# A change to a kernel

A Trainium2 kernel in raw Bass. Each change is traced through the code before it is run; then its result is given, and at the end why.

## The inputs

The reference program's inputs, by name, type and shape:

~~~text
x: float32 [2, 512, 1024]
ctx_4096: float32 [2, 1024, 1024]
L0_attn_Wqkv: float32 [1024, 768]
L0_attn_bqkv: float32 [768]
L0_attn_Wo: float32 [256, 1024]
L0_attn_bo: float32 [1024]
L0_xattn_x1_scale: float32 [1]
L0_xattn_x1_zp: float32 [1]
L0_xattn_x2_scale: float32 [1]
L0_xattn_x2_zp: float32 [1]
L0_ffn_c1_w: float32 [16, 1024]
L0_ffn_c2_w: float32 [3584, 16]
L0_ffn_w1: float32 [3584, 1024]
L0_ffn_w2t: float32 [3584, 1024]
~~~

## The kernel

This version passes the check below. Parts that the changes do not touch are left out, as marked.

~~~python
from contextlib import ExitStack
import concourse.bass as bass
from concourse import mybir
P = 128
F32 = mybir.dt.float32
F32R = mybir.dt.float32r
BF16 = mybir.dt.bfloat16
ALU = mybir.AluOpType
ACT = mybir.ActivationFunctionType
AX = mybir.AxisListType
KB = 1024
BANK = 512
# ... lines 13 to 21 left out
    both = lambda kind, a: [(kind, a, 0), (kind, a, 1)]
# ... lines 23 to 61 left out
def nth_chain(rnd, t):
    return next(n for n, (r, first, count) in enumerate(CHAINS) if r == rnd and first <= t < first + count)
def decoder_layer(nc, x_in, xT_in, ctx_in, wqkv, bqk, bv, wo, bo, s1, z1, s2, z2, c1, c2, w1, w2, out):
    D = x_in.shape[2]
    NT = x_in.shape[0]
    NB = 2
    TB = NT // NB
    KD = D // P
    HD = wqkv.shape[3]
    DC = HD // P
# ... lines 72 to 74 left out
    NG = c2.shape[0]
    GH = c2.shape[2]
    GJ = GH // P
    SB = TB * P
    PAIRS = NT // 2
    SCALE = 1.0 / 16.0
    assert (D, NT, HD, GH, SB, HD ** 0.5) == (1024, 8, 256, BANK // 2, BANK, 1 / SCALE)
# ... lines 82 to 89 left out
    x = at("x", 0, [P, NT, D], F32)
# ... lines 91 to 96 left out
    q_hi, q_lo, k_hi, k_lo, v_hi, v_lo = (
        [at(f"{n}{b}", 144 + 24 * b + 4 * i, [P, TB, HD] if n[0] == "v" else [P, DC, SB], F32R) for b in range(NB)]
        for i, n in enumerate(("q_hi", "q_lo", "k_hi", "k_lo", "v_hi", "v_lo")))
    xn = at("xn", 192, [P, 2, D], F32)
    ctx_raw = at("ctx_raw", 48, [P, 2, D], F32)
    ctx_slot = [ctx_raw[:, 0, :], ctx_raw[:, 1, :], xn[:, 0, :], xn[:, 1, :]]
    probs = at("probs", 56, [P, TB, SB], F32)
    q2 = [at("q2_0", 32, [P, KD, D], BF16), at("q2_1", 96, [P, KD, D], BF16)]
    pT_hi = at("pT_hi", 64, [P, TB, SB], F32R)
    pT_lo = at("pT_lo", 72, [P, TB, SB], F32R)
    oT_hi = [at(f"oT_hi{b}", kb, [P, DC, SB], F32R) for b, kb in enumerate((80, 56))]
    oT_lo = [at(f"oT_lo{b}", kb, [P, DC, SB], F32R) for b, kb in enumerate((84, 60))]
    Wo_raw = at("Wo_raw", 88, [P, DC, D], F32)
    Wo_hi = at("Wo_hi", 112, [P, DC, D], F32R)
    Wo_lo = at("Wo_lo", 120, [P, DC, D], F32R)
    q2_sum = [at(f"q2_sum{b}", kb, [P, D], F32R) for b, kb in enumerate((200, 88))]
    spread = at("spread", 152, [P, 2, D], BF16)
    ones_r = at("ones_r", 204, [P, P], F32R)
    corr = at("corr", 128, [P, NB, D], F32)
    q1 = at("q1", 136, [P, 4, D], BF16)
    q1T = at("q1T", 160, [P, 4, KD, P], BF16)
    xn3 = [at(f"xn3_{i}", kb, [P, D], F32) for i, kb in enumerate((112, 116, 144, 148))]
    c1_raw = at("c1_raw", 142, [P, KD, RANK], F32)
    c1_cut = at("c1_cut", 156, [P, KD, SLOTS, RANK], F32R)
    H = KD // 2
    T_hi = {n: at(f"T{n}_hi", 96 + 16 * i, [P, H, SB], F32R) for i, n in enumerate((1, 2, 4))}
    T_lo = {n: at(f"T{n}_lo", 104 + 16 * i, [P, H, SB], F32R) for i, n in enumerate((1, 2, 4))}
    h_hi = at("h_hi", 144, [P, GJ, NT * P], F32R)
    h_lo = at("h_lo", 152, [P, GJ, NT * P], F32R)
    w2_hi = at("w2_hi", 160, [P, GJ, D], F32R)
    w2_lo = at("w2_lo", 168, [P, GJ, D], F32R)
    lo_r11, lo_r12, lo_r21, lo_r22, cut_tmp, lo_A11, lo_S1, slot0, slot1, slot2 = (
        at(n, 176 + 2 * i, [P, H, P], F32R) for i, n in enumerate((
            "lo_r11", "lo_r12", "lo_r21", "lo_r22", "cut_tmp", "lo_A11", "lo_S1", "slot0", "slot1", "slot2")))
    r11, r12, r21, r22, tmp = (at(n, 176 + 2 * i, [P, H, P], F32) for i, n in enumerate((
        "r11", "r12", "r21", "r22", "tmp")))
    raws = (r11, r12, r21, r22)
    T_raw = {n: at(f"T{n}_raw", 104 + 16 * i, [P, H, SB], F32) for i, n in enumerate((1, 2, 4))}
    T_raw[3] = at("T3_raw", 80, [P, H, SB], F32)
    T3_part = at("T3_part", 64, [P, H, SB], F32)
    w2_raw = at("w2_raw", 168, [P, GJ, D], F32)
    sums = at("sums", 144, [P, 2, GJ, NT * P], F32)
    pick = at("pick", 196, [P, NT, GH], BF16)
    pick_pair = at("pick_pair", 196, [P, 2, 2, GH], BF16)
    mask_T = [at("mask_T0", 198, [P, TB, GJ, P], BF16), at("mask_T1", 150, [P, TB, GJ, P], BF16)]
    u_stack = at("u_stack", 200, [P, NT * P], F32R)
    c2_raw = at("c2_raw", 204, [P, GH], F32)
    c2_stack = at("c2_stack", 205, [P, GH], F32R)
    bo_b = at("bo_b", 200, [P, D], F32)
# ... lines 146 to 160 left out
    stats = small("stats", [P, NT, 12], F32)
    sdev = small("sdev", [P, NT], F32)
    mv = small("mv", [P, NT, 2], F32)
    rstd = small("rstd", [P, NT], F32)
    nmr = small("nmr", [P, NT], F32)
# ... lines 166 to 168 left out
    smax = small("smax", [P, NT], F32)
    nbias = small("nbias", [P, NT], F32)
    qmul = small("qmul", [P, NT], F32)
    qadd = small("qadd", [P, NT], F32)
    psum_row = small("psum_row", [P, NT], F32)
    q1_sum = small("q1_sum", [P, NT], F32)
    pinv = small("pinv", [P, NT], F32)
    rowbias = small("rowbias", [P, NT], F32)
    bmax = small("bmax", [P, BANK // BLK], F32)
    cmax = small("cmax", [P, BANK // BLK], F32)
    mean32 = {1: smax, 2: nbias}
    var = {1: bmax, 2: cmax}
    with ExitStack() as ctx:
        banks = ctx.enter_context(nc.psum_tensor("bank", [P, 8 * BANK], F32))
        bank = [banks[:, i * BANK:(i + 1) * BANK] for i in range(8)]
        score_bank = [bank[6], bank[7]]
        rinv, newt, root, rstd_ps, nmr_ps = (score_bank[0][:, i * NT:(i + 1) * NT] for i in range(5))
        row_sum = {rnd: score_bank[0][:, (4 + rnd) * NT:(5 + rnd) * NT] for rnd in (1, 2)}
        u_bank = [bank[nth("U", 0) % RING], bank[U1_BANK]]
# ... lines 188 to 190 left out
        x_loaded = [sem(f"x_loaded{t}") for t in range(NT)]
# ... lines 192 to 201 left out
        stored = sem("stored")
# ... lines 203 to 254 left out
        w2_lo_done = sem("w2_lo_done")
# ... lines 256 to 271 left out
        unit_done = sem("unit_done")
        unit_added = sem("unit_added")
        def job_bank(*job):
            return bank[nth(*job) % RING]
        def job_pair(kind, a):
            n = nth(kind, a, 0) % RING
            assert n % 2 == 0 and nth(kind, a, 1) == nth(kind, a, 0) + 1
            return banks[:, n * BANK:(n + 2) * BANK]
        def token_pair(p, h):
            return (slice(None), slice(4 * h, 4 * h + 4), slice(2 * p * P, 2 * (p + 1) * P))
# ... lines 282 to 285 left out
        def value_halves(b, i):
            first, second = (bank[7], job_bank("V", b, i)) if (b, i) == (0, 0) else 2 * (job_bank("V", b, i),)
            return first[:, 0:HD], second[:, HD:2 * HD]
        NU = 2 * NT
# ... lines 290 to 301 left out
        def tile_order(g):
            first = isinstance(g, int) and g == 0
            return list(range(NT)) if first else list(range(TB, NT)) + list(range(TB))
# ... lines 305 to 310 left out
        def unit_banks(g):
            return FIRST_BANKS if isinstance(g, int) and g == 0 else UNIT_BANKS
        def last_unit_on(g, b):
            return max(p for p in range(NU) if unit_banks(g)[p] == b)
# ... lines 315 to 327 left out
        def _(sp):
            def load_x(*tiles):
                for t in tiles:
                    sp.dma_start(x[:, t, :], x_in[t]).then_inc(x_loaded[t], 16)
            def load_W(i, *halves):
                for h in halves:
                    k = slice(h * KD // 2, (h + 1) * KD // 2)
                    sp.dma_start(W_raw[:, i, k, :], wqkv[i][:, k, :]).then_inc(W_loaded[i][h], 16)
# ... lines 336 to 339 left out
            for dst, src in ((bqk_s[:, :], bqk), (bv_b[:, :], bv.partition_broadcast(P)),
                             (bo_b[:, :], bo.partition_broadcast(P))):
                sp.dma_start(dst, src).then_inc(bias_loaded, 16)
# ... lines 343 to 345 left out
            sp.dma_start(xT_raw[:, :, :], xT_in).then_inc(xT_loaded, 16)
            for i, src in enumerate((s1, z1, s2, z2)):
                sp.dma_start(qp[:, i:i + 1], src.partition_broadcast(P)).then_inc(qp_loaded, 16)
            sp.wait_ge(mm_done, nth("Q", 0, 3) + 1)
            for i in range(NB * KD):
                if i >= 4:
                    sp.wait_ge(q2_done, i - 3)
                sp.dma_start(ctx_slot[i % 4], ctx_in[i]).then_inc(ctx_loaded[i % 4], 16)
            def load_r(g, i):
                r, a = divmod(i, 2)
                sp.dma_start(raws[i][:, :, :].rearrange("p k m -> p (k m)"),
                             w1[g * GJ + r][:, a * BANK:(a + 1) * BANK]).then_inc(r_loaded[i], 16)
            def load_w2(g, j):
                sp.dma_start(w2_raw[:, j, :], w2[g * GJ + j]).then_inc(w2_loaded[j], 16)
            def load_c2(g):
                for i in range(SLOTS):
                    sp.dma_start(c2_raw[RANK * i:RANK * (i + 1), :], c2[g]).then_inc(c2_loaded, 16)
            sp.wait_ge(mm_done, nth("V", 1, 1) + 1)
            sp.dma_start(c1_raw[:, :, :], c1).then_inc(c1_loaded, 16)
            sp.wait_ge(mm_done, nth("O", 1, 1) + 1)
            for i in range(4):
                load_r(0, i)
            for j in range(GJ):
                load_w2(0, j)
            def turn_q1(t):
                if t >= 4:
                    sp.wait_ge(mm_done, nth("XA", t - 4, 1) + 1)
                sp.wait_ge(q1_done, t + 1)
                sp.dma_start_transpose(q1T[:, t % 4, :, :], q1[:, t % 4, :]).then_inc(q1T_loaded[t % 4], 16)
            for t in range(4):
                turn_q1(t)
            sp.wait_ge(mm_done, nth("CB", 1, 1) + 1)
            load_c2(0)
            for t in range(4, NT):
                turn_q1(t)
            sp.wait_ge(c2_done, 1)
            load_c2(1)
            def turn_mask(g, n):
                sp.wait_ge(pick_ready, g * PAIRS + (n + 1))
                sp.sem_inc(turning, 1)
                half = slice(2 * (n % 2), 2 * (n % 2) + 2)
                sp.dma_start_transpose(mask_T[n // 2][:, half, :, :].rearrange("p t r m -> p (t r) m"),
                                       pick_pair[:, n % 2, :, :].rearrange("p t h -> p (t h)")
                                       ).then_inc(mask_loaded[n], 16)
            def next_group(g, last, masks=True):
                sp.wait_ge(hid_done, g * 4 + 4)
                for i in (2, 3, 0, 1):
                    load_r(g + 1, i)
                if not last:
                    sp.wait_ge(c2_done, g + 2)
                    load_c2(g + 2)
                if masks:
                    sp.wait_ge(masked, fast(g + 1, MASKED, -1))
                    turn_mask(g + 1, 0)
                    turn_mask(g + 1, 1)
                sp.wait_ge(unit_done, g * NU + NU)
                for j in range(GJ):
                    load_w2(g + 1, j)
                if masks:
                    turn_mask(g + 1, 2)
                    turn_mask(g + 1, 3)
            for g in range(PLAIN - 1):
                next_group(g, False, masks=False)
            with sp.Fori(PLAIN - 1, NG - 2) as g:
                next_group(g, False)
            next_group(NG - 2, True)
            for p in range(1, NU - 2, 2):
                t = tile_order(NG - 1)[p // 2]
# ... lines 414 to 424 stand in the diff
            pool.wait_ge(ident_zeroed, 1)
            nc.gpsimd.affine_select(out=id_f[:, :], in_=id_f[:, :], compare_op=ALU.not_equal, fill=1.0,
                                    base=0, pattern=[[-1, P]], channel_multiplier=1).then_inc(ident_ready, 1)
            for n, i in enumerate(W_ORDER):
                for h in range(2):
                    if (n, h) == (0, 0):
                        pool.wait_ge(V_hi_done, 1)
                    else:
                        pool.wait_ge(W_hi_done, 2 * n + h)
                    k = slice(h * KD // 2, (h + 1) * KD // 2)
                    nc.gpsimd.tensor_tensor(W_lo[:, i, k, :], W_raw[:, i, k, :], W_hi[:, i, k, :].bitcast(F32),
                                            ALU.subtract).then_inc(W_lo_done, 1)
            pool.wait_ge(bias_loaded, 48)
            def add_bo(*tiles):
                for t in tiles:
                    if t < TB:
                        pool.wait_ge(normed, t + 1)
                    else:
                        pool.wait_ge(mv_done, t + 1)
                    nc.gpsimd.tensor_tensor(x[:, t, :], x[:, t, :], bo_b[:, :], ALU.add).then_inc(bo_added, 1)
            def lo_xT(p):
                for h in range(2):
                    pool.wait_ge(xT_hi_done, 2 * p + h + 1)
                    at_pair = token_pair(p, h)
                    nc.gpsimd.tensor_tensor(xT_lo[1][at_pair], xT_raw[at_pair], xT_hi[1][at_pair].bitcast(F32),
                                            ALU.subtract).then_inc(xT_lo_done, 1)
            add_bo(0, 1, 2, 3)
            lo_xT(0)
            add_bo(4)
            lo_xT(1)
            add_bo(5)
            def add_q2(b, i):
                if i == 1:
                    if b == 0:
                        pool.wait_ge(bo_added, NT)
                    else:
                        pool.wait_ge(Wo_lo_done, 1)
                else:
                    pool.wait_ge(summing, b * (KD - 2) + i - 1)
                pool.wait_ge(q2_done, b * KD + i + 1)
                add = q2_sum[b][:, :].bitcast(F32) if i > 1 else q2[b][:, 0, :]
                nc.gpsimd.tensor_tensor(q2_sum[b][:, :], add, q2[b][:, i, :],
                                        ALU.add).then_inc(q2_summed if i == KD - 1 else summing, 1)
            def cut_Wo():
# ... lines 469 to 471 left out
            def convert_ctx(*tiles):
                for i in tiles:
# ... lines 474 to 476 left out
                    nc.gpsimd.tensor_scalar(q2[i // KD][:, i % KD, :], ctx_slot[i % 4], -(ROUND + CENTRE), 1.0,
                                            ALU.add, ALU.mult).then_inc(q2_done, 1)
# ... lines 479 to 500 left out
            def add_corr(t):
                pool.wait_ge(normed, TB + t + 1)
                pool.wait_ge(bank_free, nth("CB", t // TB, 1) + 1)
                nc.gpsimd.tensor_tensor(x[:, t, :], x[:, t, :], corr[:, t // TB, :], ALU.add).then_inc(corr_added, 1)
            def norm3(t):
# ... lines 506 to 508 left out
                nc.gpsimd.tensor_scalar(xn3[t % 4][:, :], x[:, t, :], rstd[:, t:t + 1], nmr[:, t:t + 1], ALU.mult,
                                        ALU.add).then_inc(normed3, 1)
# ... lines 511 to 513 left out
            def lo_w2(g, j):
                pool.wait_ge(w2_hi_done, g * GJ + (j + 1))
                nc.gpsimd.tensor_tensor(w2_lo[:, j, :], w2_raw[:, j, :], w2_hi[:, j, :].bitcast(F32), ALU.subtract).then_inc(w2_lo_done, 1)
# ... lines 517 to 519 left out
            def T_step(dst, a, b, op, half):
                k = slice(2 * half, 2 * half + 2)
                a, b = (v[:, k, :].bitcast(F32) for v in (a, b))
                nc.gpsimd.tensor_tensor(dst[:, k, :], a, b, op).then_inc(T_summing, 1)
                steps[0] += 1
                pool.wait_ge(T_summing, steps[0])
            def sum_T1(half):
                T_step(T_raw[1], B12[0], B11[0], ALU.subtract, half)
                T_step(T_raw[1], T_raw[1], B12[1], ALU.add, half)
                T_step(T_raw[1], T_raw[1], B11[1], ALU.subtract, half)
            def sum_T2(half):
                T_step(T_raw[2], B22[0], T_raw[1], ALU.subtract, half)
                T_step(T_raw[2], T_raw[2], B22[1], ALU.add, half)
            def sum_T4(half):
                T_step(T_raw[4], B21[0], T_raw[2], ALU.subtract, half)
                T_step(T_raw[4], T_raw[4], B21[1], ALU.add, half)
            def sum_T3(half):
                T_step(T3_part, B22[0], B12[0], ALU.subtract, half)
                T_step(T3_part, T3_part, B22[1], ALU.add, half)
                T_step(T_raw[3], T3_part, B12[1], ALU.subtract, half)
            def lo_T(n, half):
                pool.wait_ge(T_hi_done, 2 * (1, 2, 4, 3).index(n) + half + 1)
                k = slice(2 * half, 2 * half + 2)
# ... lines 543 to 545 left out
            for t in range(NT):
# ... lines 547 to 550 left out
            nc.gpsimd.tensor_scalar(order[:, :], order[:, :], PICK_STEP, 0.0, ALU.mult, ALU.add).then_inc(order_ready, 1)
# ... lines 552 to 555 left out
            for t in range(6, NT):
# ... lines 557 to 560 left out
            pool.wait_ge(mm_done, nth("XA", NT - 1, 1) + 1)
# ... lines 562 to 583 left out
            def combine(g, n, dst, a, b, op):
                nc.gpsimd.tensor_tensor(dst[:, :, :], a[:, :, :], b[:, :, :], op).then_inc(comb_done, 1)
                pool.wait_ge(comb_done, fast(g, 4, n))
            def add_mask(g, dst, part, r, b):
                for n in range(2):
                    pool.wait_ge(mask_loaded[2 * b + n], (g - PLAIN) * 16 + 16)
                nc.gpsimd.tensor_tensor(by_tile(dst), by_tile(part), mask_of(r, b), ALU.add).then_inc(masked, 1)
            with pool.Fori(PLAIN, NG) as g:
                pool.wait_ge(r_loaded[2], g * 16 + 16)
                pool.wait_ge(r_loaded[3], g * 16 + 16)
                combine(g, 0, tmp, r21, r22, ALU.add)
# ... lines 595 to 614 left out
        def _(act):
            def roots(rnd, t):
                n = nth_chain(rnd, t)
                s = slice(t, t + CHAINS[n][2])
# ... lines 619 to 631 left out
            def norm(rnd, t):
# ... lines 633 to 639 left out
                dst = xn[:, t % 2, :]
                mul, add = (qmul, qadd) if rnd == 1 else (rstd, nmr)
                func = ACT.Relu if rnd == 1 else ACT.Identity
                nc.scalar.activation(dst, x[:, t, :], func, bias=add[:, t:t + 1],
# ... lines 644 to 658 left out
            def hi_W(i, h):
                act.wait_ge(W_loaded[i][h], 16)
                k = slice(h * KD // 2, (h + 1) * KD // 2)
                nc.scalar.activation(W_hi[:, i, k, :], W_raw[:, i, k, :], ACT.Copy).then_inc(W_hi_done, 1)
            def hi_Q(b, c):
# ... lines 664 to 666 left out
                dst = (q_hi if c < DC else k_hi)[b]
                nc.scalar.activation(dst[:, c % DC, :], job_bank("Q", b, c)[:, :], ACT.Identity,
                                     bias=bqk_s[:, c:c + 1], scale=1.0).then_inc(hi_done, 1)
            def hi_V(b, i):
# ... lines 671 to 673 left out
                if (b, i) == (0, 0):
                    for s, pv in enumerate(value_halves(0, 0)):
                        last = nc.scalar.activation(v_hi[0][:, s, :], pv, ACT.Copy)
                    last.then_inc(hi_done, 1)
# ... lines 678 to 722 left out
            def hi_w2(g, j):
                act.wait_ge(w2_loaded[j], g * 16 + 16)
                if isinstance(g, int) and g == 0:
                    act.wait_ge(mm_done, nth("XA", NT - 1, 1) + 1)
                nc.scalar.activation(w2_hi[:, j, :], w2_raw[:, j, :], ACT.Copy).then_inc(w2_hi_done, 1)
            def hi_T_sum(n, half):
                act.wait_ge(T_summing, {1: 3, 2: 8, 4: 12, 3: 17}[n] + {1: 3, 2: 2, 4: 2, 3: 3}[n] * half)
                k = slice(2 * half, 2 * half + 2)
                nc.scalar.activation(T_hi[n][:, k, :], T_raw[n][:, k, :], ACT.Copy).then_inc(T_hi_done, 1)
            def copy_p1(g):
                act.wait_ge(prod_done, fast(g, PRODS, 0))
                nc.scalar.activation(p1, bank[0][:, :], ACT.Copy).then_inc(p1_copied, 1)
# ... lines 735 to 740 left out
            def hi_h(g, r, b):
# ... lines 742 to 747 left out
                nc.scalar.activation(h_hi[:, r, b * SB:(b + 1) * SB], bank[c_bank(g, r, b)][:, :],
# ... lines 749 to 865 left out
            plain_hi(0, 3)
            hi_u(0)
            both(hi_T, 2, 6)
            both(hi_T, 2, 7)
            hi_w2(0, 0)
            hi_w2(0, 1)
            hi_u(1)
            hi_h(0, *FIRST_ORDER[0])
            hi_h(0, *FIRST_ORDER[1])
            act.wait_ge(c2_loaded, 2 * 16 * SLOTS)
            act.wait_ge(score_done, PAIRS)
            nc.scalar.activation(c2_stack[:, :], c2_raw[:, :], ACT.Copy).then_inc(c2_hi_done, 1)
            hi_h(0, *FIRST_ORDER[2])
            hi_h(0, *FIRST_ORDER[3])
            for i in range(4):
                plain_hi(1, i)
            both(hi_T_sum, 1)
            both(hi_T_sum, 2)
            both(hi_T_sum, 4)
            hi_w2(1, 0)
            hi_w2(1, 1)
            for c in PLAIN_ORDER:
                hi_h(1, *c)
            both(hi_T_sum, 3)
            with act.Fori(PLAIN, NG) as g:
                act.wait_ge(hid_done, g * 4)
                act.wait_ge(r_loaded[0], g * 16 + 16)
                hi_A(g, 0, r11, slot0)
                act.wait_ge(comb_done, fast(g, 4, 0))
                hi_A(g, 1, tmp, slot1)
                act.wait_ge(comb_done, fast(g, 4, 1))
                hi_A(g, 2, tmp, slot2)
                copy_p1(g)
                act.wait_ge(r_loaded[1], g * 16 + 16)
                hi_A(g, 3, r12, slot0)
                hi_w2(g, 0)
                act.wait_ge(prod_done, fast(g, PRODS, 1))
                act.wait_ge(comb_done, fast(g, 4, 2))
                hi_A(g, 4, r21, slot1)
                hi_w2(g, 1)
                act.wait_ge(prod_done, fast(g, PRODS, 2))
                act.wait_ge(comb_done, fast(g, 4, 3))
                hi_A(g, 5, r11, slot2)
                hi_h(g, 0, 0)
                act.wait_ge(r_loaded[3], g * 16 + 16)
# ... lines 911 to 916 stand in the diff
            def link(ins, off=0):
                chained[0] += 1
                ins.then_inc(vec, 1)
                dve.wait_ge(vec, chained[0] + off)
            def free(ins):
                ins.then_inc(bank_free, 1)
            def stats_of(t, kind=None):
                for n in range(2):
                    if kind:
                        dve.wait_ge(bank_free, nth(kind, t, n) + 1)
                    ins = nc.vector.bn_stats(stats[:, t, 6 * n:6 * n + 6], x[:, t, n * BANK:(n + 1) * BANK])
                link(ins)
                nc.vector.bn_aggr(mv[:, t, :], stats[:, t, :]).then_inc(mv_done, 1)
            def mean_of(rnd, kind, t):
                dve.wait_ge(bank_free, nth(kind, t, 1) + 1)
                nc.vector.tensor_scalar(mean32[rnd][:, t:t + 1], row_sum[rnd][:, t:t + 1], -1.0 / (32 * D), None,
                                        ALU.mult).then_inc(mean_ready, 1)
            def norm_scale(rnd, t):
                n = nth_chain(rnd, t)
                s = slice(t, t + CHAINS[n][2])
                mean, minus, variances = mv[:, s, 0], -1.0, mv[:, s, 1]
                if on_act(rnd, t):
                    mean, minus, variances = mean32[rnd][:, s], 32.0, var[rnd][:, s]
                dve.wait_ge(sdev_ready, n + 1)
                link(nc.vector.reciprocal(rinv[:, s], sdev[:, s]))
                link(nc.vector.scalar_tensor_tensor(newt[:, s], variances, EPS, rinv[:, s], ALU.add, ALU.mult))
                link(nc.vector.scalar_tensor_tensor(root[:, s], sdev[:, s], 0.25, newt[:, s], ALU.mult, ALU.add))
                link(nc.vector.reciprocal(rstd_ps[:, s], root[:, s]))
                if rnd == 1:
                    nc.vector.tensor_scalar(qmul[:, s], rstd_ps[:, s], inv1, None, ALU.mult)
                    link(nc.vector.scalar_tensor_tensor(nmr_ps[:, s], mean, minus, rstd_ps[:, s], ALU.mult, ALU.mult))
                    nc.vector.tensor_scalar(qadd[:, s], nmr_ps[:, s], inv1, qp[:, 1:2], ALU.mult,
                                            ALU.add).then_inc(rstd_ready, 1)
                else:
                    nc.vector.reciprocal(rstd[:, s], root[:, s])
                    nc.vector.scalar_tensor_tensor(nmr[:, s], mean, minus, rstd_ps[:, s], ALU.mult,
                                                   ALU.mult).then_inc(rstd_ready, 1)
            def lo_T(rnd, t, halves=(0, 1)):
                for h in halves:
                    job = ("T1" if rnd == 0 else "T3", t, h)
                    dve.wait_ge(hi_done, nth_hi(*job) + 1)
                    k, m = slice(4 * h, 4 * h + 4), slice((t % TB) * P, (t % TB + 1) * P)
                    free(nc.vector.tensor_tensor(
                        xT_lo[t // TB][:, k, m], job_bank(*job)[:, :].rearrange("p (k m) -> p k m", k=4),
                        xT_hi[t // TB][:, k, m].bitcast(F32), ALU.subtract))
            def norm_xT(p):
# ... lines 963 to 966 left out
                for h in range(2):
                    part = xT_raw[token_pair(p, h)]
                    link(nc.vector.tensor_tensor(part, part, scale, ALU.mult))
                    last = nc.vector.tensor_tensor(part, part, shift, ALU.add)
                    if h == 0:
                        last.then_inc(xT_normed, 1)
                free(last)
            def lo_Q(b, c):
                dve.wait_ge(hi_done, nth_hi("Q", b, c) + 1)
                hi, lo = (q_hi, q_lo) if c < DC else (k_hi, k_lo)
                free(nc.vector.scalar_tensor_tensor(
                    lo[b][:, c % DC, :], job_bank("Q", b, c)[:, :], bqk_s[:, c:c + 1],
                    hi[b][:, c % DC, :].bitcast(F32), ALU.add, ALU.subtract))
            def lo_V(b, i):
                dve.wait_ge(mm_done, nth("V", b, i) + 1)
                if (b, i) == (0, 0):
                    for pv in value_halves(0, 0):
                        last = nc.vector.tensor_tensor(pv, pv, bv_b[:, :], ALU.add)
                    last.then_inc(vbias_added, 1)
                    dve.wait_ge(hi_done, nth_hi("V", 0, 0) + 1)
                    for s, pv in enumerate(value_halves(0, 0)):
                        last = nc.vector.tensor_tensor(v_lo[0][:, s, :], pv, v_hi[0][:, s, :].bitcast(F32), ALU.subtract)
                    free(last)
                    return
                pv = job_bank("V", b, i)[:, :].rearrange("p (t d) -> p t d", t=2)
                nc.vector.tensor_tensor(
                    pv, pv, bv_b[:, :].rearrange("p (o d) -> p o d", o=1).to_broadcast([P, 2, HD]),
                    ALU.add).then_inc(vbias_added, 1)
# ... lines 995 to 1009 left out
            def lo_PT(b, i):
                dve.wait_ge(hi_done, nth_hi("PT", b, i) + 1)
                m = slice(i * P, (i + 1) * P)
# ... lines 1013 to 1019 left out
            def add_WO(t):
                dve.wait_ge(bo_added, t + 1)
                dve.wait_ge(mm_done, nth("WO", t, 1) + 1)
                if on_act(1, t):
                    nc.vector.scalar_tensor_tensor(x[:, t, :], job_pair("WO", t), pinv[:, t:t + 1], x[:, t, :], ALU.mult,
                                                   ALU.add, accum_out=row_sum[1][:, t:t + 1]).then_inc(bank_free, 2)
                    mean_of(1, "WO", t)
                else:
                    nc.vector.scalar_tensor_tensor(x[:, t, :], job_pair("WO", t), pinv[:, t:t + 1], x[:, t, :], ALU.mult,
                                                   ALU.add).then_inc(bank_free, 2)
            def round_ctx(i):
                r = ctx_slot[i % 4]
                dve.wait_ge(ctx_scaled, i + 1)
                nc.vector.tensor_scalar(r, r, QMAX, ROUND, ALU.min, ALU.add).then_inc(ctx_rounded, 1)
            def round_q1(t):
                r = xn[:, t % 2, :]
                dve.wait_ge(normed, TB + t + 1)
                nc.vector.tensor_scalar(r, r, QMAX, ROUND, ALU.min, ALU.add).then_inc(q1_rounded, 1)
            def copy_CB(b):
                for n in range(2):
                    dve.wait_ge(mm_done, nth("CB", b, n) + 1)
                    free(nc.vector.tensor_scalar(corr[:, b, n * BANK:(n + 1) * BANK], job_bank("CB", b, n)[:, :],
                                                 cs, None, ALU.mult))
            def row_biases():
                dve.wait_ge(q1_done, NT)
                nc.vector.tensor_scalar(rowbias[:, :], q1_sum[:, :], rb_mul, rb_add, ALU.mult,
                                        ALU.add).then_inc(rowbias_ready, 1)
            def add_XA(t):
                dve.wait_ge(corr_added, t + 1)
                dve.wait_ge(mm_done, nth("XA", t, 1) + 1)
                nc.vector.scalar_tensor_tensor(x[:, t, :], job_pair("XA", t), s12, x[:, t, :], ALU.mult, ALU.add,
                                               accum_out=row_sum[2][:, t:t + 1]).then_inc(bank_free, 2)
                mean_of(2, "XA", t)
            def lo_u(b):
                dve.wait_ge(u_hi_done, b + 1)
                for q in (1, 3):
                    quarter = slice(32 * q, 32 * q + 32)
# ... lines 1057 to 1062 left out
            def cut_c2(g, off=0):
                dve.wait_ge(c2_loaded, g * (16 * SLOTS) + 16 * SLOTS)
                half = slice(P // 2, P)
# ... lines 1066 to 1068 left out
            def late_c2():
                half = slice(P // 2, P)
# ... lines 1071 to 1073 left out
            def pick_first(g, n, off=0):
# ... lines 1075 to 1079 left out
                wide = [P, BANK // BLK, BLK]
# ... lines 1081 to 1093 left out
            def lo_h(g, r, b):
                dve.wait_ge(h_hi_done, g * 4 + (c_order(g).index((r, b)) + 1))
                s = slice(b * SB, (b + 1) * SB)
                nc.vector.scalar_tensor_tensor(h_lo[:, r, s], bank[c_bank(g, r, b)][:, :], 0.0,
                                               h_hi[:, r, s].bitcast(F32), ALU.max, ALU.subtract).then_inc(h_lo_done, 1)
            def add_sum(dst, src, part):
                return nc.vector.tensor_tensor(dst, bank[src][:, :], part, ALU.add).then_inc(sum_done, 1)
# ... lines 1101 to 1107 left out
            def make_c11(g):
                dve.wait_ge(hid_done, g * 4 + 1)
                dve.wait_ge(masked, fast(g, MASKED, 0))
                add_sum(bank[4][:, :], 4, p1)
# ... lines 1112 to 1114 left out
            def make_v22(g):
                add_sum(bank[1][:, :], 3, u4)
            def make_c12(g):
                dve.wait_ge(hid_done, g * 4 + 3)
                dve.wait_ge(masked, fast(g, MASKED, 1))
                add_sum(bank[2][:, :], 2, u4_masked)
            def make_c22(g):
# ... lines 1122 to 1124 left out
                nc.vector.tensor_tensor(by_tile(bank[1][:, :]), by_tile(bank[1][:, :]), mask_of(1, 1),
                                        ALU.add).then_inc(sum_done, 1)
            def make_c21(g):
                dve.wait_ge(hid_done, g * 4 + 4)
                dve.wait_ge(masked, fast(g, MASKED, 2))
                add_sum(bank[0][:, :], 0, u7)
            def add_unit(g, p):
                t, n = tile_order(g)[p // 2], p % 2
                c = slice(n * BANK, (n + 1) * BANK)
                dve.wait_ge(unit_done, g * NU + (p + 1))
                if isinstance(g, int) and g == 0:
                    if p == 0:
                        dve.wait_ge(rowbias_ready, 1)
                        dve.wait_ge(normed3, NT)
                    nc.vector.scalar_tensor_tensor(x[:, t, c], bank[unit_banks(g)[p]][:, :], rowbias[:, t:t + 1],
                                                   x[:, t, c], ALU.add, ALU.add).then_inc(unit_added, 1)
                else:
                    nc.vector.tensor_tensor(x[:, t, c], bank[unit_banks(g)[p]][:, :], x[:, t, c],
                                            ALU.add).then_inc(unit_added, 1)
# ... lines 1144 to 1177 left out
            nc.vector.tensor_scalar(d1, qp[:, 1:2], -1.0, CENTRE, ALU.mult, ALU.add)
            link(nc.vector.tensor_scalar(d2, qp[:, 3:4], -1.0, CENTRE, ALU.mult, ALU.add))
            nc.vector.tensor_tensor(cs, s12, d1, ALU.mult)
            link(nc.vector.tensor_tensor(rb_mul, s12, d2, ALU.mult))
            nc.vector.scalar_tensor_tensor(rb_add, rb_mul, float(D), d1, ALU.mult, ALU.mult).then_inc(qp_ready, 1)
# ... lines 1183 to 1205 left out
            nc.vector.tensor_scalar(ones_r[:, :], id_f[:, :], 0.0, 1.0, ALU.mult, ALU.add).then_inc(ones_r_ready, 1)
# ... lines 1207 to 1264 left out
            pick_first(0, 3)
            dve.wait_ge(score_done, PAIRS)
            late_c2()
            lo_h(0, 0, 1)
            lo_h(0, 1, 1)
            def unit_sums(g, off=0):
                pick_first(g + 1, 0, off)
                for p in range(4):
                    add_unit(g, p)
                pick_first(g + 1, 1, off)
                for p in range(4, NU):
                    add_unit(g, p)
                pick_first(g + 1, 2, off)
                pick_first(g + 1, 3, off)
            def fast_start(g):
                make_u2(g)
                make_u4(g)
            def fast_rest(g):
                make_c11(g)
                lo_h(g, 0, 0)
                make_u7(g)
                make_v22(g)
                make_c22(g)
                make_c12(g)
                lo_h(g, 1, 1)
                lo_h(g, 0, 1)
                make_c21(g)
                lo_h(g, 1, 0)
            for g in range(1, PLAIN):
                unit_sums(g - 1)
                dve.wait_ge(score_done, g * PAIRS + PAIRS)
                cut_c2(g + 1)
                for c in PLAIN_ORDER:
                    lo_h(g, *c)
            unit_sums(PLAIN - 1)
            fast_start(PLAIN)
            before = chained[0]
            links = 1 + 4 * PAIRS
            with dve.Fori(PLAIN, NG - 1) as g:
                off = (g - PLAIN) * links
                dve.wait_ge(score_done, g * PAIRS + PAIRS)
                cut_c2(g + 1, off)
                fast_rest(g)
                unit_sums(g, off)
# ... lines 1309 to 1316 stand in the diff
                n = nth(*job)
                if n >= RING:
                    pe.wait_ge(bank_free, n - RING + 1)
            def made(*job):
                pe.wait_ge(bank_free, nth(*job) + 1)
            def split_mm(dst, pairs, between=lambda n: None, open_ended=False):
                for n, ((ah, al), (bh, bl)) in enumerate(pairs):
                    between(n)
                    nc.tensor.matmul(dst, ah, bh, start=n == 0, stop=False)
                    nc.tensor.matmul(dst, ah, bl, start=False, stop=False)
                    last = nc.tensor.matmul(dst, al, bh, start=False, stop=n == len(pairs) - 1 and not open_ended)
                return last
            def transpose_norm(rnd, t):
                if rnd == 2:
                    pe.wait_ge(normed3, t + 1)
                else:
                    pe.wait_ge(normed, t + 1)
                for h in range(2):
                    job = ("T1" if rnd == 0 else "T3", t, h)
                    take_bank(*job)
                    for k in range(4):
                        c = slice((4 * h + k) * P, (4 * h + k + 1) * P)
                        src = xn3[t % 4][:, c] if rnd == 2 else xn[:, t % 2, c]
                        last = nc.tensor.transpose(job_bank(*job)[:, k * P:(k + 1) * P], src, id_f[:, :])
                    last.then_inc(mm_done, 1)
            def spread_rows(p):
                pe.wait_ge(rstd_ready, nth_chain(0, TB) + 1)
                take_bank("R", p)
                for s, rows in enumerate((rstd, nmr)):
                    for i in range(2):
                        t, c = TB + 2 * p + i, (2 * s + i) * P
                        last = nc.tensor.transpose(job_bank("R", p)[:, c:c + P],
                                                   rows[:, t:t + 1].to_broadcast([P, P]), id_f[:, :])
                last.then_inc(mm_done, 1)
            def first_values(between):
                out = value_halves(0, 0)
                cols = [slice(s * P, (s + 1) * P) for s in range(2)]
                for s in range(2):
                    if s == 0:
                        pe.wait_ge(V_hi_done, 1)
                    else:
                        take_bank("V", 0, 0)
                    pe.wait_ge(hi_done, nth_hi("T1", s, 1) + 1)
                    for k in range(KD):
# ... lines 1361 to 1368 left out
                for s in range(2):
                    made("T1", s, 1)
                    for k in range(KD):
                        last = nc.tensor.matmul(out[s], xT_lo[0][:, k, cols[s]], W_hi[:, 2, k, :], start=False,
# ... lines 1373 to 1375 left out
                last.then_inc(mm_done, 1)
            def project_qk(b, c):
# ... lines 1378 to 1380 left out
                m = slice((c % DC) * P, (c % DC + 1) * P)
# ... lines 1382 to 1384 left out
            def project_v(b, i, halfway=lambda: None):
# ... lines 1386 to 1389 left out
                for s in range(2):
# ... lines 1391 to 1395 left out
                    m = slice((2 * i + s) * P, (2 * i + s + 1) * P)
                    last = split_mm(job_bank("V", b, i)[:, s * HD:(s + 1) * HD],
                                    [((xT_hi[b][:, k, m], xT_lo[b][:, k, m]), (W_hi[:, 2, k, :], W_lo[:, 2, k, :]))
                                     for k in range(KD)], second_half)
                last.then_inc(mm_done, 1)
            def scores(b, i):
# ... lines 1402 to 1404 left out
                m = slice(i * P, (i + 1) * P)
# ... lines 1406 to 1408 left out
            def transpose_probs(b, i):
                take_bank("PT", b, i)
                pe.wait_ge(exp_done, b * TB + i + 1)
                for k in range(TB):
                    last = nc.tensor.transpose(job_bank("PT", b, i)[:, k * P:(k + 1) * P],
                                               probs[:, i, k * P:(k + 1) * P], id_f[:, :])
                last.then_inc(mm_done, 1)
            def mix_values(b, c):
# ... lines 1417 to 1419 left out
                m = slice(c * P, (c + 1) * P)
# ... lines 1421 to 1423 left out
            def project_out(t):
# ... lines 1425 to 1428 left out
                m = slice((t % TB) * P, (t % TB + 1) * P)
                for n in range(2):
                    take_bank("WO", t, n)
                    c = slice(n * BANK, (n + 1) * BANK)
# ... lines 1433 to 1435 left out
            def column_sums(b):
                pe.wait_ge(ones_r_ready, 1)
                pe.wait_ge(q2_summed, b + 1)
                for n in range(2):
                    take_bank("CB", b, n)
                    nc.tensor.matmul(job_bank("CB", b, n)[:, :], ones_r[:, :], q2_sum[b][:, n * BANK:(n + 1) * BANK],
                                     start=True, stop=True).then_inc(mm_done, 1)
            def quantised_product(t):
# ... lines 1444 to 1448 left out
                for n in range(2):
                    take_bank("XA", t, n)
                    for k in range(KD):
                        last = nc.tensor.matmul(job_bank("XA", t, n)[:, :], q1T[:, t % 4, k, :],
                                                q2[t // TB][:, k, n * BANK:(n + 1) * BANK],
                                                start=k == 0, stop=k == KD - 1)
                    last.then_inc(mm_done, 1)
            def rank_projection(b):
# ... lines 1457 to 1462 left out
                for part in (xT_hi, xT_lo):
# ... lines 1464 to 1467 left out
                    for k in range(KD):
                        last = nc.tensor.matmul(u_bank[b][:, :], c1_cut[:, k].rearrange("p s r -> p (s r)"),
                                                part[b][:, k, :], start=k == 0 and part is xT_hi,
                                                stop=k == KD - 1 and part is xT_lo)
                last.then_inc(u1_done if b else mm_done, 1)
            def score_pair(g, n):
# ... lines 1474 to 1485 left out
                for s in range(2):
                    t = 2 * pair_order(g)[n] + s
                    last = nc.tensor.matmul(score_bank[n % 2][:, s * GH:(s + 1) * GH], u_stack[:, t * P:(t + 1) * P],
                                            c2_stack[:, :], start=True, stop=True)
                last.then_inc(score_done, 1)
            def product(dst, hi, lo, B, first, closed=False, between=lambda n: None):
                B_hi, B_lo = B
                for k in range(H):
                    between(k)
                    nc.tensor.matmul(dst, hi[:, k, :], B_hi[:, k, :], start=first and k == 0, stop=False)
                    nc.tensor.matmul(dst, hi[:, k, :], B_lo[:, k, :], start=False, stop=False)
                    last = nc.tensor.matmul(dst, lo[:, k, :], B_hi[:, k, :], start=False, stop=closed and k == H - 1)
                return last
            def hidden_mask(g, r, b):
                pe.wait_ge(pick_ready, g * PAIRS + (pair_order(g).index(2 * b + 1) + 1))
                for i in range(TB):
                    last = nc.tensor.matmul(bank[c_bank(g, r, b)][:, i * P:(i + 1) * P],
                                            pick[:, TB * b + i, r * P:(r + 1) * P], id_b[:, :], start=False,
                                            stop=i == TB - 1)
                last.then_inc(hid_done, 1)
            def opening_mask(g, r, b):
                for i in range(TB):
                    nc.tensor.matmul(bank[c_bank(g, r, b)][:, i * P:(i + 1) * P],
                                     pick[:, TB * b + i, r * P:(r + 1) * P], id_b[:, :], start=i == 0, stop=False)
            def hidden_bank(g, b):
                if isinstance(g, int) and g == 0:
                    pe.wait_ge(bank_free, last_in(b) + 1)
                else:
                    before = g - 1
                    pe.wait_ge(unit_added, before * NU + (last_unit_on(before, b) + 1))
            def plain_hidden(g, r, b, between=lambda n: None, opened=False):
                dst = bank[c_bank(g, r, b)][:, :]
                if not opened:
                    hidden_bank(g, c_bank(g, r, b))
                for a in range(2):
                    i = 2 * r + a
                    pe.wait_ge(A_lo_done, cuts_before(g) + i + 1)
                    last = product(dst, (slot0, slot1, slot2, cut_tmp)[i], (lo_A11, lo_r12, lo_r21, lo_r22)[i], xT_block(a, b),
                                   a == 0 and not opened, a == 1 and opened, lambda k: between(H * a + k))
                if opened:
                    last.then_inc(hid_done, 1)
            def fast_hidden(g):
                def cut_ready(i):
                    pe.wait_ge(A_lo_done, cuts_before(g) + (i + 1))
                hidden_bank(g, 0)
                cut_ready(0)
                product(bank[0][:, :], slot0, lo_A11, B11, True, True).then_inc(prod_done, 1)
                hidden_bank(g, 2)
                cut_ready(1)
                pe.wait_ge(T_lo_done, 2)
                product(bank[2][:, :], slot1, lo_S1, (T_hi[1], T_lo[1]), True, True).then_inc(prod_done, 1)
                hidden_bank(g, 1)
                cut_ready(2)
                pe.wait_ge(T_lo_done, 4)
                product(bank[1][:, :], slot2, cut_tmp, (T_hi[2], T_lo[2]), True, True).then_inc(prod_done, 1)
                hidden_bank(g, 4)
                cut_ready(3)
                product(bank[4][:, :], slot0, lo_r12, B21, True, True).then_inc(hid_done, 1)
                hidden_bank(g, 3)
                cut_ready(4)
                pe.wait_ge(T_lo_done, 8)
                product(bank[3][:, :], slot1, lo_r21, (T_hi[3], T_lo[3]), True, True).then_inc(hid_done, 1)
                cut_ready(5)
                pe.wait_ge(sum_done, summed(g, "u4"))
                product(bank[2][:, :], slot2, lo_r11, B22, True, True).then_inc(hid_done, 1)
                cut_ready(6)
                pe.wait_ge(p1_copied, fast(g, 1, 0))
                product(bank[0][:, :], slot0, lo_r22, (T_hi[4], T_lo[4]), True, True).then_inc(hid_done, 1)
            def take_unit_bank(g, p):
                banks = unit_banks(g)
                b = banks[p]
                if b in banks[:p]:
                    before = max(q for q in range(p) if banks[q] == b)
                    pe.wait_ge(unit_added, g * NU + (before + 1))
                elif b in [c_bank(g, *c) for c in c_order(g)]:
                    pe.wait_ge(h_lo_done, g * 4 + ([c_bank(g, *c) for c in c_order(g)].index(b) + 1))
                elif b == 3 and not (isinstance(g, int) and g < PLAIN):
                    pe.wait_ge(sum_done, summed(g, "v22"))
                else:
                    if b == U1_BANK:
                        pe.wait_ge(u_stacked, 3)
                    hidden_bank(g, b)
            def outputs(g, last_group=False):
                for p in range(NU):
                    t, n = tile_order(g)[p // 2], p % 2
                    if p % NT == 0:
                        first_half = isinstance(g, int) and g == 0
                        pe.wait_ge(h_lo_done, g * 4 + (4 if p else 2 if first_half else 3))
# ... lines 1574 to 1586 stand in the diff
            for i in range(WARM):
                nc.tensor.transpose(bank[7][:, (i % 4) * P:(i % 4 + 1) * P], id_f[:, :], id_f[:, :])
            transpose_norm(0, 0)
            transpose_norm(0, 1)
            first_values(lambda: transpose_norm(0, 2))
            transpose_norm(0, 3)
            project_v(0, 1)
            project_qk(0, 0)
            spread_rows(0)
            project_qk(0, 1)
            spread_rows(1)
            project_qk(0, 2)
            project_qk(0, 3)
            pe.wait_ge(xT_lo_done, 2)
            project_v(1, 0)
            for i in range(TB):
                scores(0, i)
            pe.wait_ge(xT_lo_done, 4)
            for c in range(4):
                project_qk(1, c)
            project_v(1, 1)
            for i in range(TB):
                transpose_probs(0, i)
            for i in range(TB):
                scores(1, i)
            mix_values(0, 0)
            mix_values(0, 1)
            for i in range(TB):
                transpose_probs(1, i)
            project_out(0)
            project_out(1)
            mix_values(1, 0)
            mix_values(1, 1)
            for t in range(2, 6):
                project_out(t)
            column_sums(0)
            project_out(6)
            quantised_product(0)
            column_sums(1)
            project_out(7)
            quantised_product(1)
            for t in range(2, 7):
                quantised_product(t)
            transpose_norm(2, 0)
# ... lines 1631 to 1667 left out
            with pe.Fori(PLAIN, NG - 1) as g:
                outputs(g)
                fast_hidden(g + 1)
            outputs(NG - 1, True)
def kernel(x, ctx_4096, L0_attn_Wqkv, L0_attn_bqkv, L0_attn_Wo, L0_attn_bo, L0_xattn_x1_scale, L0_xattn_x1_zp,
# ... lines 1673 to 1678 left out
    B, S, D = x.shape
    HD = D // 4
    nt, kd, ni = B * S // P, D // P, L0_ffn_w1.shape[0] // P
    c1, c2, w1, w2 = (np.asarray(a) for a in (L0_ffn_c1_w, L0_ffn_c2_w, L0_ffn_w1, L0_ffn_w2t))
    rank = c1.shape[0]
    laid = {
        "x_in": x.reshape(nt, P, D),
        "xT_in": x[1].T.reshape(kd, P, S).transpose(1, 0, 2),
        "ctx_in": ctx.reshape(B * kd, P, D),
# ... lines 1688 to 1690 left out
        "wo": np.asarray(L0_attn_Wo).reshape(HD // P, P, D).transpose(1, 0, 2),
# ... lines 1692 to 1695 left out
        "c2": c2.reshape(-1, BANK // 2, rank).transpose(0, 2, 1),
        "w1": w1.reshape(ni, P, kd, P).transpose(0, 3, 2, 1).reshape(ni, P, D),
        "w2": w2.reshape(ni, P, D),
# ... lines 1699 to 1702 left out
    out = nc.dram_tensor("out", (nt, P, D), F32, kind="ExternalOutput").ap()
    decoder_layer(nc, *args, out)
    r = run_bass_kernel_spmd(nc, [arrays], core_ids=[0])
    return r.results[0]["out"].reshape(B, S, D)
~~~

## The check

Each version is built for the chip and then run in the instruction-level simulator with its race detector on. The run must end, and the outputs must be finite and agree with the reference within bounds. A version can fail by a data race, a semaphore race, a deadlock, NaN or inf, wrong values, a read of memory that it has not written, or a refusal by the build. The simulator fills memory that was never written with NaN and refuses most reads of bytes that still belong to an earlier tile.

## Change 1, to the kernel above

~~~diff
--- before.py
+++ after.py
@@ -414,11 +414,10 @@
                 sp.wait_ge(unit_added, (NG - 1) * NU + p + 1)
                 sp.dma_start(out[t], x[:, t, :]).then_inc(stored, 16)
             t = tile_order(NG - 1)[NT - 1]
-            for n in range(2):
-                c = slice(n * BANK, (n + 1) * BANK)
-                sp.wait_ge(unit_added, (NG - 1) * NU + NU - 1 + n)
+            for n, c in ((NU - 1, slice(0, BANK)), (NU + 1, slice(BANK + GH, D))):
+                sp.wait_ge(unit_added, (NG - 1) * NU + n)
                 sp.dma_start(out[t][:, c], x[:, t, c]).then_inc(stored, 16)
-            sp.wait_ge(stored, 16 * (NT + 1))
+            sp.wait_ge(stored, 16 * (NT + 2))
         @block.gpsimd
         def _(pool):
             nc.gpsimd.memset(id_f[:, :], 0.0).then_inc(ident_zeroed, 1)
@@ -911,6 +910,9 @@
                 hi_A(g, 6, r22, slot0)
                 for c in FAST_ORDER[1:]:
                     hi_h(g, *c)
+            t, c = tile_order(NG - 1)[NT - 1], slice(BANK, BANK + GH)
+            act.wait_ge(unit_added, NG * NU)
+            act.dma_start(out[t][:, c], x[:, t, c]).then_inc(stored, 16)
         @block.vector
         def _(dve):
             chained = [0]
@@ -1309,8 +1311,14 @@
                 fast_start(g + 1)
             assert chained[0] - before == links
             fast_rest(NG - 1)
-            for p in range(NU):
+            for p in range(NU - 1):
                 add_unit(NG - 1, p)
+            t = tile_order(NG - 1)[NT - 1]
+            for n in range(2):
+                c = slice(BANK + n * GH, BANK + (n + 1) * GH)
+                dve.wait_ge(unit_done, NG * NU + n)
+                nc.vector.tensor_tensor(x[:, t, c], bank[unit_banks(NG - 1)[NU - 1 - 4 * n]][:, 0:GH], x[:, t, c],
+                                        ALU.add).then_inc(unit_added, 1)
         @block.tensor
         def _(pe):
             def take_bank(*job):
@@ -1574,13 +1582,19 @@
                     m, c = slice(t * P, (t + 1) * P), slice(n * BANK, (n + 1) * BANK)
                     take_unit_bank(g, p)
                     dst = bank[unit_banks(g)[p]][:, :]
-                    for j in range(GJ):
-                        if p == 0:
-                            pe.wait_ge(w2_lo_done, g * GJ + (j + 1))
-                        nc.tensor.matmul(dst, h_hi[:, j, m], w2_hi[:, j, c], start=j == 0, stop=False)
-                        nc.tensor.matmul(dst, h_hi[:, j, m], w2_lo[:, j, c], start=False, stop=False)
-                        last = nc.tensor.matmul(dst, h_lo[:, j, m], w2_hi[:, j, c], start=False, stop=j == GJ - 1)
-                    last.then_inc(unit_done, 1)
+                    parts = [(dst, c)]
+                    if last_group and p == NU - 1:
+                        spare = bank[unit_banks(g)[p - 4]]
+                        parts = [(b[:, 0:GH], slice(c.start + i * GH, c.start + (i + 1) * GH)) for i, b in enumerate((dst, spare))]
+                        pe.wait_ge(unit_added, g * NU + p - 3)
+                    for dst, c in parts:
+                        for j in range(GJ):
+                            if p == 0:
+                                pe.wait_ge(w2_lo_done, g * GJ + (j + 1))
+                            nc.tensor.matmul(dst, h_hi[:, j, m], w2_hi[:, j, c], start=j == 0, stop=False)
+                            nc.tensor.matmul(dst, h_hi[:, j, m], w2_lo[:, j, c], start=False, stop=False)
+                            last = nc.tensor.matmul(dst, h_lo[:, j, m], w2_hi[:, j, c], start=False, stop=j == GJ - 1)
+                        last.then_inc(unit_done, 1)
                     if not last_group and p in (1, 4, 9, 13):
                         score_pair(g + 1, (1, 4, 9, 13).index(p))
             pe.wait_ge(ident_ready, 1)
~~~

### Trace

1. Diff, hunk by hunk.
   - SP tail: the last tile leaves as columns 0:512 and 768:1024. The waits are `(NG-1)*NU + 15` and `+ 17`. The final `stored` wait becomes `16 * (NT + 2)`.
   - ACT tail: after the Fori, one wait on `unit_added` and a DMA of `x[:, t, 512:768]`, which adds 16 to `stored`.
   - DVE tail: `add_unit` runs for p = 0..14. Two half adds of 256 columns follow, from banks `unit_banks[15]` and `unit_banks[11]`.
   - PE `outputs`: unit 15 of the last group becomes two parts of 256 columns, one in its own bank and one in `spare`. A wait on `unit_added` is added, with one `unit_done` increment per part.

2. Constants. The assert gives D = 1024, NT = 8, GH = 256 and BANK = 512. So NU = 16, and `GJ = GH // P` = 2. Let G = (NG-1)*16; then NG*NU = G + 16.

3. SP count. The loop `for p in range(1, NU - 2, 2)` gives p = 1, 3, ..., 13, which is 7 stores. The new loop gives 2 and ACT gives 1, so 10 stores add 160. `16 * (NT + 2)` = 160. The old count, 7 + 2 = 9 = NT + 1, agrees.

4. Does each SP wait cover its columns? The tuple entry `(NU - 1, slice(0, BANK))` waits for G + 15, which means adds 0..14 have completed. Unit 14 has n = 0 and t = `tile_order(NG-1)[7]`, and it wrote columns 0:512. The second entry waits for G + 17. DVE makes 15 + 2 = 17 increments in the last group, so this value is reached and only by the last add. That add wrote `BANK + GH` to 1024, the columns stored.

5. ACT wait. `act.wait_ge(unit_added, NG * NU)` is G + 16, reached by the n = 0 half add, which wrote 512:768. ACT reads those columns while DVE may be writing 768:1024; the byte ranges are disjoint. The three stores cover 0:512, 512:768 and 768:1024 of `out[t]`, with no overlap and no hole.

6. Can ACT hang there or stall others? The new lines stand at the indent of the function body, after the Fori over PLAIN..NG-1. The last `hi_h` calls come before them in program order. Nothing that PE or DVE awaits from ACT is printed after them. The wait needs PE and DVE.

7. Is an ACT-issued DMA legal? The Trainium skill's DMA page has HWDGE issued from SP and ACT, plain copies included. This is an fp32 to fp32 copy from SBUF to DRAM with rows of 1 KiB, which suits that queue.

8. Could `stored` on two queues be a semaphore race? The same page warns that with several DMAs in flight on one semaphore, an intermediate value proves nothing about any one of them. The only printed wait is for 160, the sum of all ten stores. No proper subset reaches it, so their order does not matter.

9. PE, early trips. For any group with `last_group` False, or p < 15, `parts = [(dst, c)]`. The loop body is then the old one, with one increment. For p = 0 the `w2_lo_done` waits remain at j = 0 and 1.

10. PE, p = 15 in the last group. n = 1 and c = slice(512, 1024). `parts` is built before the inner loop rebinds `dst` and `c`, so `c.start` = 512 for both entries, giving 512:768 in `dst[:, 0:256]` and 768:1024 in `spare[:, 0:256]`. Operands are [128, 128] stationary and [128, 256] moving, with fp32 output inside one bank. Each part opens with `start=j == 0` and closes at j = 1. The six matmuls are the products the whole unit had.

11. Do the values match on DVE? n = 0 reads `bank[unit_banks(NG - 1)[15]][:, 0:256]` into 512:768. n = 1 has index 15 - 4 = 11, into 768:1024. PE uses `unit_banks(g)[p - 4]` = index 11. Both sides agree. Each add has one PSUM input and one SBUF input, which is legal.

12. Who still reads the spare bank when PE writes it? Unit 11's result is read by `add_unit(NG-1, 11)`. PE waits for `g * NU + p - 3` = G + 12, so adds 0..11 are complete. DVE reaches add 11 from `unit_done` G + 12, which PE issued before unit 15, so there is no cycle.

13. Could units 12..14 use that same bank, or unit 15 share it? The table `UNIT_BANKS` is left out. A repeat among 12..14 would be a conflict, and a repeat at 15 would overwrite the first half. Printed lines bound this: `score_pair` in `outputs` uses banks 6 and 7 for other groups, leaving banks 0..5. `hidden_bank` for the next fast group takes 0, 2, 1, 4, 3, waiting on `last_unit_on` each. A rotation of five or six banks fits that design, and in either one indices 11..15 are all different. This is fit, not proof; the table itself stays unseen.

14. Bank conflict between the halves. After part 0, PE writes `spare` while DVE reads `dst`; given step 13 these are different banks. The first part's `start` clears bits only in its own bank. DVE's first half add waits for `unit_done` = NG*NU = G + 16, since units 0..14 give G + 15 and part 0 gives one more. The second waits for G + 17, given by part 1. The increments ride on the last matmul of each part, and matmuls complete in program order.

15. Other waiters on the changed counts. `unit_done` beyond G is waited on in print only by DVE in the last group; `next_group(NG - 2, True)` stops at (NG-1)*NU = G. `unit_added` above G is waited on by the SP tail, ACT, PE's new wait for G + 12 and PE's `take_unit_bank`, whose values for p ≤ 15 come from adds 0..14. For p = 15 the earlier index is at most 14.

16. Removed material. The whole-unit add for p = 15 carried a wait for G + 16, which the two half waits replace. No link count changes, because neither add uses `link`, and the assert on `links` stands before this tail.

17. Weighing. No printed line shows a fault. The riskiest new access is the PE write into the spare bank, closed by `pe.wait_ge(unit_added, g * NU + p - 3)` if index 11 is not reused by units 12..15. The forecast is a pass, with the remaining doubt on that hidden table and on two queues sharing `stored`.

Verdict before the run: it passes the check (chance of passing: 88 in 100).

### Result

The version passed the check. It also gave the right result on a Trainium2 chip.

## Why change 1 passed

A near version failed with a data race:

~~~text
PsumBankConflict: PSUM bank conflict (core 0): DVE READ(bank) and the earlier PE WRITE(bank) both use PSUM bank 1, partitions 0-31, and nothing orders them: the earlier instruction is PE instruction #3614 and engine DVE is only synchronized with PE instructions through #3608.
Prior Instruction I-4422 :  PE Matmult out=[dt.float32@bank_set+768:[[4096, 128], [1, 256]]] in=[dt.float32r@w2_hi_105_set+1792:[[2048, 128], [1, 256]], dt.float32r@h_lo_104_set+1408:[[2048, 128], [1, 128]]] start_tensor_calc=False stop_tensor_calc=True tile_size=(128, 128) tile_position=(0, 0)  update:S[unit_done]++1
[cut]
~~~

From that version to this one:

~~~diff
--- before.py
+++ after.py
@@ -1318,5 +1318,5 @@
                 c = slice(BANK + n * GH, BANK + (n + 1) * GH)
                 dve.wait_ge(unit_done, NG * NU + n)
-                nc.vector.tensor_tensor(x[:, t, c], bank[unit_banks(NG - 1)[NU - 1]][:, n * GH:(n + 1) * GH], x[:, t, c],
+                nc.vector.tensor_tensor(x[:, t, c], bank[unit_banks(NG - 1)[NU - 1 - 4 * n]][:, 0:GH], x[:, t, c],
                                         ALU.add).then_inc(unit_added, 1)
         @block.tensor
@@ -1585,5 +1585,7 @@
                     parts = [(dst, c)]
                     if last_group and p == NU - 1:
-                        parts = [(dst[:, i * GH:(i + 1) * GH], slice(c.start + i * GH, c.start + (i + 1) * GH)) for i in range(2)]
+                        spare = bank[unit_banks(g)[p - 4]]
+                        parts = [(b[:, 0:GH], slice(c.start + i * GH, c.start + (i + 1) * GH)) for i, b in enumerate((dst, spare))]
+                        pe.wait_ge(unit_added, g * NU + p - 3)
                     for dst, c in parts:
                         for j in range(GJ):
~~~

The easiest place to break is the last output unit, now split so that DVE adds the first 256 columns while PE multiplies the second 256. The near version put both halves in one PSUM bank, `dst[:, i * GH:(i + 1) * GH]`. Its message names the pair: a DVE READ and a PE write at `bank_set+768`, which is bank 1, columns 256:512, from the last matmul of the second half. DVE was synchronized through #3608, six matmuls before #3614; that gap is the six matmuls of the second part.

The rule, in the message and in the Trainium skill's PSUM page, is that two engines may not use one bank and quadrant at once, even at different columns. The first half's `unit_done` increment orders DVE only after the first half.

This version writes the second half to `spare = bank[unit_banks(g)[p - 4]]`, and DVE reads index `NU - 1 - 4 * n` from column 0, so the concurrent read and write use different banks. The spare bank held unit 11; `pe.wait_ge(unit_added, g * NU + p - 3)` waits for (NG-1)*16 + 12, after DVE's add 11 has read it. A run without that wait is not run. The table `UNIT_BANKS` is not printed.

The trace in hindsight. The forecast was right. Step 14 decided it: PE writes `spare` while DVE reads `dst`, in separate banks; step 12 closed the reuse of unit 11's bank at the count for 12 adds. Step 13 rested on the left-out table and guessed "A rotation of five or six banks". The near message shows that unit 15 uses bank 1, and the pass shows no conflict between index 11's bank and units 12 to 15, though not the table's full order. The doubt over two queues sharing `stored` is settled for the checker by the pass, and the one complete wait at 160 fits the skill's rule. The chip run also gave the right result.

To carry over. When a PSUM unit is split so that one engine reads the first part while PE writes the next, check that the parts lie in different banks, not just different columns, and that PE waits for the last reader of the borrowed bank.
